# A change to a kernel

A Trainium2 kernel in Tile for eight cores. Each change is traced through the code before it is run; then its result is given, and at the end why.

## The inputs

From the reference program:

~~~python
kernel_name = 'mk_adaln_ffn_d1_seqx_r4_d07a2f'
~~~

The reference program's inputs, by name, type and shape, before any split over the cores:

~~~text
x: bfloat16 [64, 64, 1024]
cond_512: bfloat16 [64, 128]
L0_cond_weights: bfloat16 [4, 64, 64, 3]
L0_cond_biases: bfloat16 [4, 64]
L0_cond_mod_w: bfloat16 [4, 64, 128]
L0_cond_mod_b: bfloat16 [4, 64]
L0_ffn_W_up: bfloat16 [1024, 1024]
L0_ffn_gate_w: bfloat16 [4, 1024]
L0_ffn_expert_bias: bfloat16 [4]
L0_ffn_lora_A: bfloat16 [4, 8, 1024]
L0_ffn_lora_B: bfloat16 [4, 1024, 8]
~~~

## The kernel

This version passes the check below. Lines that stand in the diff are not repeated here, as marked.

~~~python
import math
from concourse import mybir, bass
from concourse.masks import make_identity
from concourse.libnrt import (
    PhysicalAddress, get_dma_mask_from_physical, logical_to_physical_core_id)
F32 = mybir.dt.float32
BF = mybir.dt.bfloat16
H = mybir.dt.float16
U32 = mybir.dt.uint32
ALU = mybir.AluOpType
ACT = mybir.ActivationFunctionType
AX = mybir.AxisListType
B, C, L, NP = 8, 64, 1024, 4
SC = 1.0 / 24.0
EPS = 1e-8
CORES = ("core_a", "core_b", "hbm")
def input_shard_spec():
    return {"x": (CORES, None, None), "cond_512": (CORES, None)}
def kernel(tc, ins, outs):
    nc = tc.nc
    V, S, G, T, SP = nc.vector, nc.scalar, nc.gpsimd, nc.tensor, nc.sync
    x, cond = ins["x"], ins["cond_512"]
    w, bias = ins["L0_cond_weights"], ins["L0_cond_biases"]
    mw, mb = ins["L0_cond_mod_w"], ins["L0_cond_mod_b"]
    wup, gw = ins["L0_ffn_W_up"], ins["L0_ffn_gate_w"]
    eb, la, lb = ins["L0_ffn_expert_bias"], ins["L0_ffn_lora_A"], ins["L0_ffn_lora_B"]
    out = outs[0].rearrange("b t h -> (b t) h")
    with (
# ... lines 29 to 35 stand in the diff
    ):
        lo, hi = slice(0, 64), slice(64, 128)
        half = (lo, hi)
        def bank():
            return PC.tile([128, 512], F32, name="pc")
        DUM = K.tile([1, 8], F32, name="DUM")
        V.memset(DUM[:], 1.0)
        S.sqrt(DUM[:], DUM[:])
        WN = K.tile([128, 2, 64, 3], BF, name="WN")
        SP.dma_start(out=WN[lo], in_=w[0:2].rearrange("t o i k -> o t (i k)"))
        SP.dma_start(out=WN[hi], in_=w[2:4].rearrange("t o i k -> o t (i k)"))
        MW = K.tile([128, 2, 128], BF, name="MW")
        SP.dma_start(out=MW[:], in_=mw.rearrange("l i d -> (l i) d").rearrange("(t p) d -> p t d", t=2))
        CN = K.tile([8, 128], BF, name="CN")
        S.dma_start(out=CN[:], in_=cond[:, :])
        RB = K.tile([8, 64], BF, name="RB")
        S.dma_start(out=RB[0:4], in_=mb[:, :])
        S.dma_start(out=RB[4:8], in_=bias[:, :])
        ZW = K.tile([128, 256], BF, name="ZW")
        V.memset(ZW[:], 0.0)
        XW = K.tile([64, 2, B, 8], BF, name="XW")
        V.memset(XW[:], 0.0)
        IB = K.tile([128, 128], BF, name="IB")
        make_identity(nc, IB[:])
        WR = K.tile([128, 64, 3], BF, name="WR")
        G.dma_start(out=WR[lo], in_=w[2])
        G.dma_start(out=WR[hi], in_=w[0])
        XN = K.tile([128, NP, 1032], BF, name="XN")
        xv = x.rearrange("b c l -> (b c) l").rearrange("(p q) l -> q p l", p=NP)
        G.dma_start(out=XN[:, 0, 4:1028], in_=xv[:, 0])
        G.dma_start(out=XW[:, 0, :, 1:8], in_=x[:, :, 0:7].rearrange("b c l -> c b l"))
        G.dma_start(out=XW[:, 1, :, 0:7], in_=x[:, :, 1017:1024].rearrange("b c l -> c b l"))
        GAN = K.tile([36, 1024], BF, name="GAN")
# ... lines 69 to 74 stand in the diff
        wps = PX.tile([128, 512], F32, name="px")
        def warm(n):
            for _ in range(n):
                T.matmul(wps[:, 0:256], ZW[:, 0:128], ZW[:], start=True, stop=True)
        ONE = K.tile([1, 128], BF, name="ONE")
        V.memset(ONE[:], 1.0)
        V.memset(XN[:, :, 0:4], 0.0)
        V.memset(XN[:, :, 1028:1032], 0.0)
        IH = K.tile([128, 128], H, name="IH")
# ... lines 84 to 91 stand in the diff
        ZMS = [K.tile([128, 128], H, name=f"ZM{i}") for i in range(2)]
        for t in ZMS:
            V.memset(t[:], 0.0)
        CA = K.tile([128, 6, 64], F32, name="CA")
        V.memset(CA[:, 3:6], 0.0)
        XFA = K.tile([128, 2, 64], BF, name="XFA")
        XFB = K.tile([128, 2, 64], BF, name="XFB")
        V.memset(XFA[:], 0.0)
        V.memset(XFB[:], 0.0)
        def win(name, P_, n, dt=H):
            v = n + 1
            s = 8 * v
            t = K.tile([P_, 2 * (s + 1) + 2], dt, name=name)
            V.memset(t[:], 0.0)
            wv = t[:, 1:1 + 2 * s].rearrange("p (w b v) -> p w b v", w=2, b=8)[:, :, :, 0:n - 1]
            rv = (t[:, 0:2 * (s + 1)].rearrange("p (w r) -> p w r", w=2)[:, :, 0:s]
                  .rearrange("p w (b v) -> p w b v", b=8)[:, :, :, 0:n])
            return wv, rv
        X1w, X1r = win("X1", 64, 7)
        Zw, Zr = win("Z", 128, 6)
        Yw, Yr = win("Y", 128, 5)
        LBT = K.tile([128, 1024], BF, name="LBT")
        V.memset(LBT[:], 0.0)
        warm(11)
        SQ = K.tile([128, 2, 64, 3], BF, name="SQ")
        S.activation(out=SQ[:], in_=WN[:], func=ACT.Square)
        MT = K.tile([128, 4, 64], BF, name="MT")
        CT = K.tile([128, 8], BF, name="CT")
        p = bank()
        for u in range(3):
            for k in range(3):
                for r in range(2):
                    n = 2 * u + r
                    ks = [q for q in range(3) if 0 <= n - q <= 3]
                    if k in ks:
                        T.matmul(p[half[r], u * 128:(u + 1) * 128], WN[:, 1, :, k],
                                 (IB if n - k in (0, 3) else I3)[:], start=k == ks[0], stop=k == ks[-1],
                                 skip_group_check=True)
        pv = p[:, 0:384].rearrange("p (u l o) -> p u l o", u=3, l=2)
        W1T = K.tile([128, 3, 64], H, name="W1T")
        W3T = K.tile([128, 3, 64], H, name="W3T")
        S.copy(W3T[:], pv[:, :, 1])
        p = bank()
        for t in range(2):
            T.matmul(p[:, t * 128:(t + 1) * 128], MW[:, t, :], IB[:], start=True, stop=True)
        T.matmul(p[:, 256:264], CN[:], IB[0:8, 0:8], start=True, stop=True)
        V.tensor_copy(out=MT[:].rearrange("p l i -> p (l i)"), in_=p[:, 0:256])
        V.tensor_copy(out=CT[:], in_=p[:, 256:264])
        p = bank()
        for t in range(2):
            for k in range(3):
                T.matmul(p[lo, t * 128:(t + 1) * 128], SQ[:, t, :, k], IB[:], start=k == 0, stop=k == 2)
        QT = K.tile([64, 2, 2, 64], BF, name="QT")
        S.copy(QT[:].rearrange("p t l o -> p (t l o)"), p[lo, 0:256])
        CV = K.tile([128, 6, 64], H, name="CV")
        wk = WN[:, 1].rearrange("p i k -> p k i")
        V.tensor_copy(out=CA[:, 0:3], in_=wk)
# ... lines 149 to 155 stand in the diff
            T.matmul(pr_[r], RB[:], sel, start=True, stop=False, skip_group_check=True)
            for l in range(4):
                T.matmul(pr_[r, l], MT[:, l], CT[:], start=False, stop=l == 3, skip_group_check=True)
        SB = K.tile([128, 8, 8], F32, name="SB")
# ... lines 160 to 166 stand in the diff
        pd = bank()
        for l in (2, 0, 1, 3):
            for r in half:
                T.matmul(pd[r, l * 8:l * 8 + 8], QT[:, l % 2, l // 2], S2[:, l], start=True, stop=True)
        DM = K.tile([128, 4, 8], F32, name="DM")
# ... lines 172 to 237 stand in the diff
                        T.matmul(pf[j][half[s], 64 * o0:64 * (o0 + e1 - e0 + 1)], lhs,
# ... lines 239 to 272 stand in the diff
            t = W.tile([P_, 2, 8, n], F32, name=f"wt{n}")
            V.tensor_tensor(out=t[:], in0=pw, in1=bcast(scale, n), op=ALU.mult)
            if sout is not None:
                u = W.tile([P_, 8], F32, name="wst")
                V.tensor_tensor(out=u[:], in0=ps, in1=scale, op=ALU.mult)
# ... lines 278 to 345 stand in the diff
            T.matmul(pw, wt[:], Zr[:, :, :, o:o + 4], start=n == 0, stop=n == 2)
        for n, wt in enumerate((CF, XFA, XFB)):
# ... lines 348 to 364 stand in the diff
                T.matmul(p[r, 256:264], W3T[:, t], YS[:], start=t == 0, stop=t == 2)
# ... lines 366 to 384 stand in the diff
        OB = [K.tile([128, n], BF, name=f"OB{c}") for c, (_, _, n) in enumerate(chunks)]
        def evac(pr, po):
            XC = W.tile([128, 2, 512], H, name="XC")
            b = 2 * pr
            S.activation(out=XC[:, 0], in_=po[0][:], func=ACT.Identity, bias=ob[:, b:b + 1], scale=osc[:, b:b + 1])
            V.tensor_scalar(out=XC[:, 1], in0=po[1][:], scalar1=osc[:, b + 1:b + 2], scalar2=ob[:, b + 1:b + 2],
                            op0=ALU.mult, op1=ALU.add)
            V.tensor_copy(out=XC[hi, :, 509:512], in_=ET[hi, b:b + 2])
            V.tensor_copy(out=XC[lo, :, 0:3], in_=ET[lo, b:b + 2])
            return XC
        def transp(XC):
            px = PX.tile([128, 2, 4, 128], H, name="px")
            XT = W.tile([128, 2, 4, 2, 64], H, name="XT")
# ... lines 398 to 403 stand in the diff
            return XT
# ... lines 405 to 423 stand in the diff
            T.transpose(pz[:], ZM[:], IH[:])
            ZT = W.tile([128, 128], H, name="ZT")
            V.tensor_copy(out=ZT[:], in_=pz[:])
            return ZT
        def ffn(pf, XT, c0, n, ks):
            for k in ks:
                T.matmul(pf[:, 0:n], XT[:, k // 4, k % 4], WT[:, k, c0:c0 + n], start=k == 0, stop=False)
        def finish_chunk(c, pf, ZT):
            pr, c0, n = chunks[c]
# ... lines 433 to 491 stand in the diff
        ov = out.rearrange("(r p t) h -> p t r h", r=8, p=NP)
        with tc.collective(replica_groups=[list(range(8))], shared_outs=[t[:] for t in LD],
                           sems=len(chunks)) as cc:
            for arm in tc.SwitchCoreId([mybir.EngineType.Pool, mybir.EngineType.SP]):
                rank = arm.logical % 8
                base = arm.logical - rank
                phys = [logical_to_physical_core_id(base + q, arm.node_id_4 & 1, trn_type="TRN2") for q in range(8)]
                if rank:
                    pa = PhysicalAddress.from_phys(phys[0])
                    mask = get_dma_mask_from_physical(arm.pa.phys, phys[0])
                    for c in range(len(chunks)):
                        cc.remote_dma(LD[c][:, rank - 1, :], OB[c][:], remote_sem=cc.sems[c],
                                      pid=pa.pnc, routing_id=pa.rid, dma_engine_mask=mask)
                else:
                    cc.wait_entry_barrier(synchronizes=[t[:] for t in LD])
                    n_inc = sum(bin(get_dma_mask_from_physical(q, phys[0])).count("1") for q in phys[1:])
                    for c, (pr, c0, n) in enumerate(chunks):
                        cs = slice(c0, c0 + n)
                        G.dma_start(out=ov[pr, :, 0, cs], in_=OB[c][:])
                        cc.wait_inc(cc.sems[c], n_inc, acquire=[LD[c][:]])
                        SP.dma_start(out=ov[pr, :, 1:8, cs], in_=LD[c][:])
~~~

## The check

Each version is built for the chip and then run in the instruction-level simulator with its race detector on. The run must end, and the outputs must be finite and agree with the reference within bounds. A version can fail by a data race, a semaphore race, a deadlock, NaN or inf, wrong values, a read of memory that it has not written, or a refusal by the build. The simulator fills memory that was never written with NaN and refuses most reads of bytes that still belong to an earlier tile. Tile gives a tile its slot at its first write; tiles of one tag take their slots in the order in which the code first writes them, while other ready work may be reordered; a deadlock over slots is found when the kernel is built.

## Change 1, to the kernel above

~~~diff
--- before.py
+++ after.py
@@ -29,7 +29,7 @@
         tc.sbuf_pool(name="cst", bufs=1) as K,
         tc.sbuf_pool(name="wrk", bufs=2) as W,
         tc.psum_pool(name="psC", bufs=3) as PC,
-        tc.psum_pool(name="psO", bufs=2) as PO,
+        tc.psum_pool(name="psA", bufs=2) as PA,
         tc.psum_pool(name="psX", bufs=1) as PX,
         tc.psum_pool(name="psF", bufs=2) as PF,
         tc.manual_schedule(),
@@ -69,6 +69,11 @@
         G.dma_start(out=GAN[0:4], in_=gw[:, :])
         G.dma_start(out=GAN[4:36], in_=la.rearrange("e r h -> (e r) h"))
         G.dma_start(out=XN[:, 1, 4:1028], in_=xv[:, 1])
+        LBN = K.tile([128, 4, 8, 8], BF, name="LBN")
+        G.dma_start(out=LBN[:].rearrange("p e t r -> p e (t r)"), in_=lb.rearrange("e (p t) r -> p e (t r)", t=8))
+        EB = K.tile([1, 8], BF, name="EB")
+        V.memset(EB[:], -3.0e38)
+        G.dma_start(out=EB[:, 0:4], in_=eb[:].unsqueeze(0))
         WT = K.tile([128, 8, 1024], BF, name="WT")
         for k in range(8):
             SP.dma_start_transpose(out=WT[:, k, :], in_=wup[:, k * 128:(k + 1) * 128])
@@ -84,8 +89,8 @@
         V.tensor_copy(out=IH[:], in_=IB[:])
         I3 = K.tile([128, 128], BF, name="I3")
         V.tensor_scalar(out=I3[:], in0=IB[:], scalar1=3.0, scalar2=None, op0=ALU.mult)
-        LGS = K.tile([128, 8], F32, name="LGS")
-        V.memset(LGS[:], -3.0e38)
+        GAT = K.tile([128, 8, 40], BF, name="GAT")
+        V.memset(GAT[:, :, 4:8], 0.0)
         AXT = [K.tile([128, 5, 64], H, name=f"AX{i}") for i in range(8)]
         for t in AXT:
             V.memset(t[:, 0:5:4], 0.0)
@@ -149,7 +154,12 @@
         for j, c in ((1, 3.0), (2, 3.0), (3, 1.0)):
             V.scalar_tensor_tensor(out=CA[:, j:j + 3], in0=wk, scalar=c, in1=CA[:, j:j + 3],
                                    op0=ALU.mult, op1=ALU.add)
-        p = PO.tile([128, 512], F32, name="po")
+        V.tensor_copy(out=CV[:], in_=CA[:])
+        IOT = K.tile([128, 4, 8], F32, name="IOT")
+        G.iota(IOT[:], pattern=[[1, 4], [0, 8]], base=0, channel_multiplier=0,
+               allow_small_or_imprecise_dtypes=True)
+        LBP = K.tile([128, 8, 4, 8], BF, name="LBP")
+        p = PA.tile([128, 512], F32, name="pa")
         pr_ = p[:, 0:64].rearrange("p (j b) -> p j b", j=8)
         sel = IB[0:8, 0:8].unsqueeze(2).broadcast_to([8, 8, 8])
         for r in half:
@@ -160,7 +170,7 @@
         V.tensor_copy(out=SB[:], in_=pr_)
         S2 = K.tile([64, 4, 8], BF, name="S2")
         V.tensor_tensor(out=S2[:], in0=SB[lo, 0:4], in1=SB[lo, 0:4], op=ALU.mult)
-        pw_ = PO.tile([128, 512], F32, name="po")
+        pw_ = PA.tile([128, 512], F32, name="pa")
         for k in range(3):
             for r in half:
                 T.matmul(pw_[r, k * 128:(k + 1) * 128], WN[:, 0, :, k], IB[:], start=True, stop=True)
@@ -172,66 +182,76 @@
         V.tensor_scalar(out=DM[:], in0=pd[:, 0:32].rearrange("p (a b) -> p a b", a=4),
                         scalar1=SC * SC, scalar2=EPS, op0=ALU.mult, op1=ALU.add)
         S.sqrt(DM[:], DM[:])
+        WF = K.tile([128, 3, 2, 64], BF, name="WF")
+        S.copy(WF[:].rearrange("p k l o -> p (k l o)"), pw_[:, 0:384])
+        CF = K.tile([128, 2, 64], BF, name="CF")
+        G.tensor_copy(out=CF[lo, 0], in_=WF[lo, 1, 1])
+        G.tensor_copy(out=CF[lo, 1], in_=WF[lo, 0, 1])
+        G.tensor_copy(out=CF[hi, 0], in_=WF[hi, 2, 1])
+        G.tensor_copy(out=CF[hi, 1], in_=WF[hi, 1, 1])
+        G.tensor_copy(out=XFA[hi, 0], in_=WF[hi, 0, 1])
+        G.tensor_copy(out=XFB[lo, 1], in_=WF[lo, 2, 1])
         C2 = K.tile([128, 2, 64], BF, name="C2")
         V.tensor_copy(out=C2[lo], in_=WR[lo, :, 1:3].rearrange("p i k -> p k i"))
         V.tensor_copy(out=C2[hi], in_=WN[hi, 0, :, 0:2].rearrange("p i k -> p k i"))
         V.reciprocal(DM[:, 2], DM[:, 2])
-        warm(7)
+        pgat = bank()
+        for k in range(8):
+            T.matmul(pgat[:, k * 36:(k + 1) * 36], GAN[:, k * 128:(k + 1) * 128], IB[0:36, 0:36],
+                     start=True, stop=True)
+        warm(6)
         def sb2(name, a, b, c, P_=128):
             t = K.tile([P_, 8], F32, name=name)
             V.scalar_tensor_tensor(out=t[:], in0=a, scalar=c, in1=b, op0=ALU.mult, op1=ALU.mult)
             return t
         asc = sb2("asc", DM[:, 2], SB[:, 3], 0.125)
         FS = [K.tile([128, 9, 64], H, name=f"FS{pr}") for pr in range(NP)]
-        def comp_ax(g, eng):
-            for i in range(4):
-                b = 4 * g + i
-                if eng[i] is S:
+        def comp_ax(pr):
+            for i, b in enumerate((2 * pr, 2 * pr + 1)):
+                if i:
                     S.mul(AXT[b][:, 1:4], W3T[:], asc[:, b:b + 1])
                 else:
-                    eng[i].tensor_scalar(out=AXT[b][:, 1:4], in0=W3T[:], scalar1=asc[:, b:b + 1], scalar2=None,
-                                         op0=ALU.mult)
-        def comp_g(g, bk, i2):
-            ii = (2 * i2, 2 * i2 + 1)
-            pgs = [bk() for _ in ii]
-            for i, pg in zip(ii, pgs):
-                T.matmul(pg[:, 0:320], C2[:], AXT[4 * g + i][:], start=True, stop=False, skip_group_check=True)
-            for i, pg in zip(ii, pgs):
-                T.matmul(pg[lo, 128:320], WN[hi, 0, :, 2], AXT[4 * g + i][hi, 1:4], start=False, stop=True,
+                    V.tensor_scalar(out=AXT[b][:, 1:4], in0=W3T[:], scalar1=asc[:, b:b + 1], scalar2=None,
+                                    op0=ALU.mult)
+        def comp_g(pr, bk):
+            pgs = [bk() for _ in range(2)]
+            for i, pg in enumerate(pgs):
+                T.matmul(pg[:, 0:320], C2[:], AXT[2 * pr + i][:], start=True, stop=False, skip_group_check=True)
+            for i, pg in enumerate(pgs):
+                T.matmul(pg[lo, 128:320], WN[hi, 0, :, 2], AXT[2 * pr + i][hi, 1:4], start=False, stop=True,
                          skip_group_check=True)
-                T.matmul(pg[hi, 0:192], WR[lo, :, 0], AXT[4 * g + i][lo, 1:4], start=False, stop=True,
+                T.matmul(pg[hi, 0:192], WR[lo, :, 0], AXT[2 * pr + i][lo, 1:4], start=False, stop=True,
                          skip_group_check=True)
             return pgs
-        def comp_gs(g, i2, pgs):
+        def comp_gs(pr, pgs):
             out_ = []
             for j, pg in enumerate(pgs):
-                i = 2 * i2 + j
-                b = 4 * g + i
-                GS = W.tile([128, 5, 64], H, name=f"GS{i}")
+                GS = W.tile([128, 5, 64], H, name=f"GS{j}")
                 (S.mul if j else V.tensor_scalar_mul)(GS[:].rearrange("p t o -> p (t o)"), pg[:, 0:320],
-                                                      gsc[:, b:b + 1])
+                                                      gsc[:, 2 * pr + j:2 * pr + j + 1])
                 out_.append(GS)
             return out_
-        def comp_h(g, j, GS):
+        def comp_h(pr, GS):
             ph = bank()
             for n, d in enumerate((0, -1, 1)):
                 for s in range(2):
-                    r = half[s ^ j]
+                    r = half[s ^ (pr == 3)]
                     T.matmul(ph[r, 64 * (d + 1):64 * (d + 6)], W1T[:, 1 - d], GS[s][:], start=n == 0,
                              stop=n == 2, skip_group_check=True)
             return ph
-        def comp_hs(g, j, ph):
-            HS = W.tile([128, 7, 64], H, name=f"HS{j}")
-            (V.tensor_scalar_mul if j else S.mul)(HS[:].rearrange("p t o -> p (t o)"), ph[:, 0:448],
-                                                  hsc[:, g, j:j + 1])
+        def comp_hs(pr, ph):
+            HS = W.tile([128, 7, 64], H, name=f"HS{pr % 2}")
+            hf = HS[:].rearrange("p t o -> p (t o)")
+            S.mul(hf[:, 0:192], ph[:, 0:192], hsc[:, pr:pr + 1])
+            V.tensor_scalar_mul(hf[:, 192:448], ph[:, 192:448], hsc[:, pr:pr + 1])
             return HS
-        def comp_f(g, HS, f):
+        def comp_f(prs, HS, f):
             u0, n_u, ks = ((-4, 5, (0, 1, 2)), (1, 4, (2, 1, 0)))[f]
-            pf = [bank() for _ in range(2)]
+            pf = [bank() for _ in prs]
             for n, k in enumerate(ks):
                 e0, e1 = max(u0 - (k - 1), -3), min(u0 + n_u - 1 - (k - 1), 3)
                 o0 = e0 + (k - 1) - u0
-                for j in range(2):
+                for j in range(len(prs)):
                     for s in range(2):
                         rh = s ^ j
                         lhs = WR[hi, :, k] if rh else WN[lo, 0, :, k]
@@ -239,34 +259,13 @@
                                  HS[j][half[rh], e0 + 3:e1 + 4],
                                  start=n == 0, stop=n == 2, skip_group_check=True)
             return pf
-        def comp_fs(g, f, pf):
+        def comp_fs(prs, f, pf):
             u0, n_u = ((-4, 5), (1, 4))[f]
-            for j in range(2):
-                pr = 2 * g + j
+            for j, pr in enumerate(prs):
                 dst = FS[pr][:, u0 + 4:u0 + 4 + n_u].rearrange("p t o -> p (t o)")
                 (S.mul if j ^ f else V.tensor_scalar_mul)(dst, pf[j][:, 0:64 * n_u], fsc[:, pr:pr + 1])
-        pobank = lambda: PO.tile([128, 512], F32, name="po")
+        pabank = lambda: PA.tile([128, 512], F32, name="pa")
         pfbank = lambda: PF.tile([128, 512], F32, name="pf")
-        comp_ax(0, (V, S, V, S))
-        gsc = sb2("gsc", SB[:, 1], SB[:, 2], SC)
-        V.tensor_copy(out=CV[:], in_=CA[:])
-        V.tensor_copy(out=W1T[:], in_=pv[:, :, 0])
-        WF = K.tile([128, 3, 2, 64], BF, name="WF")
-        S.copy(WF[:].rearrange("p k l o -> p (k l o)"), pw_[:, 0:384])
-        g01 = comp_g(0, pfbank, 0)
-        g23 = comp_g(0, bank, 1)
-        V.reciprocal(DM[:, 0:2], DM[:, 0:2])
-        hs0 = sb2("hs0", DM[:, 0], DM[:, 1], SC / 4)
-        GS01 = comp_gs(0, 0, g01)
-        hsc = K.tile([128, 2, 2], F32, name="hsc")
-        hv = hs0[:].rearrange("p (g a) -> p g a", a=4)
-        V.tensor_copy(out=hsc[lo], in_=hv[lo, :, 0:4:3])
-        V.tensor_copy(out=hsc[hi], in_=hv[hi, :, 1:3])
-        GS23 = comp_gs(0, 1, g23)
-        hA = comp_h(0, 0, GS01)
-        fsc = K.tile([128, NP], F32, name="fsc")
-        for s in range(2):
-            V.tensor_scalar(out=fsc[half[s]], in0=SB[half[s], 0, s::2], scalar1=SC, scalar2=None, op0=ALU.mult)
         def bcast(ap, n):
             return ap.unsqueeze(1).unsqueeze(3).broadcast_to([ap.shape[0], 2, 8, n])
         def stage(P_, n, pw, ps, scale, bvec, wv, sout, fix=None):
@@ -278,68 +277,88 @@
             if fix is not None:
                 fix(t)
             if sout is not None:
-                V.tensor_tensor(out=sout, in0=u[:], in1=bvec, op=ALU.add)
-            V.tensor_tensor(out=wv, in0=t[:], in1=bcast(bvec, n), op=ALU.add)
+                E.tensor_tensor(out=sout, in0=u[:], in1=bvec, op=ALU.add)
+            E.tensor_tensor(out=wv, in0=t[:], in1=bcast(bvec, n), op=ALU.add)
         def wview(p, P_, n):
             return p[0:P_, 0:16 * n].rearrange("p (w b n) -> p w b n", w=2, b=8)
+        def evec(name, op, a, b, P_=128, dt=F32):
+            t = K.tile([P_, 8], dt, name=name)
+            if op is None:
+                E.tensor_copy(out=t[:], in_=a)
+            elif isinstance(b, float):
+                E.tensor_scalar(out=t[:], in0=a, scalar1=b, scalar2=None, op0=op)
+            else:
+                E.tensor_tensor(out=t[:], in0=a, in1=b, op=op)
+            return t
+        E = G
+        comp_ax(0)
+        comp_ax(1)
+        V.reciprocal(DM[:, 0:2], DM[:, 0:2])
+        hs0 = sb2("hs0", DM[:, 0], DM[:, 1], SC / 4)
+        gsc = sb2("gsc", SB[:, 1], SB[:, 2], SC)
+        V.tensor_copy(out=W1T[:], in_=pv[:, :, 0])
         XS = K.tile([64, 2, B, 8], H, name="XS")
-        V.tensor_tensor(out=XS[:], in0=XW[:], in1=bcast(SB[lo, 0], 8), op=ALU.mult)
-        c1 = K.tile([64, 8], F32, name="c1")
-        V.tensor_tensor(out=c1[:], in0=SB[lo, 4], in1=DM[lo, 1], op=ALU.mult)
-        d01 = K.tile([64, 8], F32, name="d01")
-        V.tensor_scalar(out=d01[:], in0=hs0[lo], scalar1=4.0, scalar2=None, op0=ALU.mult)
-        X1S = K.tile([64, 8], H, name="X1S")
-        V.tensor_copy(out=X1S[:], in_=c1[:])
-        CF = K.tile([128, 2, 64], BF, name="CF")
-        G.tensor_copy(out=CF[lo, 0], in_=WF[lo, 1, 1])
-        G.tensor_copy(out=CF[lo, 1], in_=WF[lo, 0, 1])
-        G.tensor_copy(out=CF[hi, 0], in_=WF[hi, 2, 1])
-        G.tensor_copy(out=CF[hi, 1], in_=WF[hi, 1, 1])
-        G.tensor_copy(out=XFA[hi, 0], in_=WF[hi, 0, 1])
-        G.tensor_copy(out=XFB[lo, 1], in_=WF[lo, 2, 1])
-        EB = K.tile([1, 4], BF, name="EB")
-        G.dma_start(out=EB[:], in_=eb[:].unsqueeze(0))
-        LBN = K.tile([128, 4, 8, 8], BF, name="LBN")
-        G.dma_start(out=LBN[:].rearrange("p e t r -> p e (t r)"), in_=lb.rearrange("e (p t) r -> p e (t r)", t=8))
-        G.dma_start(out=XN[:, 2:4, 4:1028], in_=xv[:, 2:4])
-        IOT = K.tile([128, 4, 8], F32, name="IOT")
-        G.iota(IOT[:], pattern=[[1, 4], [0, 8]], base=0, channel_multiplier=0,
-               allow_small_or_imprecise_dtypes=True)
-        LBP = K.tile([128, 8, 4, 8], BF, name="LBP")
-        G.tensor_copy(out=LBP[:], in_=LBN[:].rearrange("p e t r -> p t e r"))
-        pL = PO.tile([128, 512], F32, name="po")
+        E.tensor_tensor(out=XS[:], in0=XW[:], in1=bcast(SB[lo, 0], 8), op=ALU.mult)
+        g0 = comp_g(0, pfbank)
+        g1 = comp_g(1, pabank)
+        GS0 = comp_gs(0, g0)
+        hsc = K.tile([128, NP], F32, name="hsc")
+        V.tensor_copy(out=hsc[lo, 0:3], in_=hs0[lo, 0:6:2])
+        V.tensor_copy(out=hsc[hi, 0:3], in_=hs0[hi, 1:6:2])
+        c1 = evec("c1", ALU.mult, SB[lo, 4], DM[lo, 1], 64)
+        d01 = evec("d01", ALU.mult, hs0[lo], 4.0, 64)
+        pL = PX.tile([128, 512], F32, name="px")
         pw = wview(pL, 64, 6)
         for k in range(3):
             T.matmul(pw, WF[lo, k, 0], XS[:, :, :, k:k + 6], start=k == 0, stop=k == 2)
-        hB = comp_h(0, 1, GS23)
         stage(64, 6, pw, None, d01[:], c1[:], X1w, None)
-        HSA = comp_hs(0, 0, hA)
-        HSB = comp_hs(0, 1, hB)
-        g4 = K.tile([128, 8], F32, name="g4")
-        V.tensor_scalar(out=g4[:], in0=gsc[:], scalar1=0.25, scalar2=None, op0=ALU.mult)
-        zb = K.tile([128, 8], F32, name="zb")
-        zq = K.tile([128, 8], F32, name="zq")
-        V.scalar_tensor_tensor(out=zb[:], in0=SB[:, 5], scalar=2.0, in1=SB[:, 2], op0=ALU.mult, op1=ALU.mult)
-        V.tensor_scalar(out=zq[:], in0=zb[:], scalar1=0.125, scalar2=None, op0=ALU.mult)
-        m3 = K.tile([128, 8], F32, name="m3")
-        V.tensor_scalar(out=m3[:], in0=asc[:], scalar1=8.0 * SC, scalar2=None, op0=ALU.mult)
-        b23 = K.tile([128, 8], F32, name="b23")
-        V.tensor_tensor(out=b23[:], in0=SB[:, 6], in1=SB[:, 3], op=ALU.mult)
-        def zfix(t):
-            V.tensor_tensor(out=t[lo, 0, :, 0], in0=t[lo, 0, :, 0], in1=zq[lo], op=ALU.subtract)
-            V.tensor_tensor(out=t[hi, 1, :, 4], in0=t[hi, 1, :, 4], in1=zq[hi], op=ALU.subtract)
-        pL = PO.tile([128, 512], F32, name="po")
+        X1S = evec("X1S", None, c1[:], None, 64, H)
+        h0 = comp_h(0, GS0)
+        GS1 = comp_gs(1, g1)
+        HS0 = comp_hs(0, h0)
+        h1 = comp_h(1, GS1)
+        pL = PX.tile([128, 512], F32, name="px")
         pw, p2 = wview(pL, 128, 5), pL[:, 256:264]
         for d in range(3):
             T.matmul(pw, CV[lo, 4 - 2 * d:6 - 2 * d, :], X1r[:, :, :, d:d + 5], start=d == 0, stop=d == 2)
         for d in range(3):
             T.matmul(p2, CV[lo, 4 - 2 * d:6 - 2 * d, :], X1S[:], start=d == 0, stop=d == 2)
+        g4 = evec("g4", ALU.mult, gsc[:], 0.25)
+        zb0 = evec("zb0", ALU.mult, SB[:, 5], 2.0)
+        zb = evec("zb", ALU.mult, zb0[:], SB[:, 2])
+        zq = evec("zq", ALU.mult, zb[:], 0.125)
+        def zfix(t):
+            E.tensor_tensor(out=t[lo, 0, :, 0], in0=t[lo, 0, :, 0], in1=zq[lo], op=ALU.subtract)
+            E.tensor_tensor(out=t[hi, 1, :, 4], in0=t[hi, 1, :, 4], in1=zq[hi], op=ALU.subtract)
         ZS = K.tile([128, 8], H, name="ZS")
         stage(128, 5, pw, p2, g4[:], zb[:], Zw, ZS[:], zfix)
-        f0 = comp_f(0, (HSA, HSB), 0)
-        comp_fs(0, 0, f0)
-        f1 = comp_f(0, (HSA, HSB), 1)
-        comp_fs(0, 1, f1)
+        m3 = evec("m3", ALU.mult, asc[:], 8.0 * SC)
+        b23 = evec("b23", ALU.mult, SB[:, 6], SB[:, 3])
+        G.tensor_copy(out=LBP[:], in_=LBN[:].rearrange("p e t r -> p t e r"))
+        E.tensor_copy(out=hsc[lo, 3:4], in_=hs0[lo, 7:8])
+        E.tensor_copy(out=hsc[hi, 3:4], in_=hs0[hi, 6:7])
+        fsc = K.tile([128, NP], F32, name="fsc")
+        for s in range(2):
+            V.tensor_scalar(out=fsc[half[s]], in0=SB[half[s], 0, s::2], scalar1=SC, scalar2=None, op0=ALU.mult)
+        fa = comp_f((0,), (HS0,), 0)
+        fb = comp_f((0,), (HS0,), 1)
+        comp_fs((0,), 0, fa)
+        comp_fs((0,), 1, fb)
+        HS1 = comp_hs(1, h1)
+        fa = comp_f((1,), (HS1,), 0)
+        comp_fs((1,), 0, fa)
+        def apply_mm(pr, us, po):
+            for u in us:
+                for s in range(2):
+                    r = half[s]
+                    for h in range(2):
+                        T.matmul(po[s][64 * h:64 * h + 64, :], FS[pr][r, u, :],
+                                 XN[r, pr, u + 512 * h:u + 512 * h + 512], start=u == 0, stop=u == 8)
+        po = [pfbank() for _ in range(2)]
+        apply_mm(0, range(0, 2), po)
+        fb = comp_f((1,), (HS1,), 1)
+        comp_fs((1,), 1, fb)
+        apply_mm(0, range(2, 4), po)
         pL = PX.tile([128, 512], F32, name="px")
         pw, p2 = wview(pL, 128, 4), pL[:, 256:264]
         for n, (wt, o) in enumerate(((CF, 1), (XFA, 0), (XFB, 2))):
@@ -348,17 +367,15 @@
             T.matmul(p2, wt[:], ZS[:], start=n == 0, stop=n == 2)
         YS = K.tile([128, 8], H, name="YS")
         stage(128, 4, pw, p2, m3[:], b23[:], Yw, YS[:])
-        def apply_mm(pr, us, po):
-            for u in us:
-                for s in range(2):
-                    r = half[s]
-                    for h in range(2):
-                        T.matmul(po[s][64 * h:64 * h + 64, :], FS[pr][r, u, :],
-                                 XN[r, pr, u + 512 * h:u + 512 * h + 512], start=u == 0, stop=u == 8)
-        po = [pobank() for _ in range(2)]
-        apply_mm(0, range(0, 6), po)
-        comp_ax(1, (V, S, V, S))
-        p = bank()
+        V.reciprocal(DM[:, 3], DM[:, 3])
+        osc = evec("osc", ALU.mult, DM[:, 3], SC)
+        e8 = evec("e8", ALU.mult, osc[:], 0.125)
+        apply_mm(0, range(4, 8), po)
+        comp_ax(2)
+        comp_ax(3)
+        S.copy(GAT[:, :, 0:4], pgat[:, 0:288].rearrange("p (k n) -> p k n", k=8)[:, :, 0:4])
+        S.copy(GAT[:, :, 8:40], pgat[:, 0:288].rearrange("p (k n) -> p k n", k=8)[:, :, 4:36])
+        p = PX.tile([128, 512], F32, name="px")
         for h in range(2):
             r = half[h]
             for t in range(3):
@@ -366,19 +383,15 @@
             for t in range(3):
                 T.matmul(p[r, 0:24].rearrange("p (b n) -> p b n", b=8), W3T[:, t], Yr[:, h, :, t:t + 3],
                          start=t == 0, stop=t == 2)
-        V.reciprocal(DM[:, 3], DM[:, 3])
-        osc = K.tile([128, 8], F32, name="osc")
-        V.tensor_scalar(out=osc[:], in0=DM[:, 3], scalar1=SC, scalar2=None, op0=ALU.mult)
-        e8 = K.tile([128, 8], F32, name="e8")
-        V.tensor_scalar(out=e8[:], in0=osc[:], scalar1=0.125, scalar2=None, op0=ALU.mult)
         ob = K.tile([128, 8], F32, name="ob")
         V.tensor_tensor(out=ob[:], in0=p[:, 256:264], in1=e8[:], op=ALU.mult)
+        E.tensor_tensor(out=ob[:], in0=ob[:], in1=SB[:, 7], op=ALU.add)
         ET = K.tile([128, 8, 3], F32, name="ET")
         b3 = lambda a: a.unsqueeze(2).broadcast_to([128, 8, 3])
         V.tensor_tensor(out=ET[:], in0=p[:, 0:24].rearrange("p (b n) -> p b n", b=8), in1=b3(e8[:]), op=ALU.mult)
-        V.tensor_tensor(out=ob[:], in0=ob[:], in1=SB[:, 7], op=ALU.add)
-        V.tensor_tensor(out=ET[:], in0=ET[:], in1=b3(SB[:, 7]), op=ALU.add)
-        apply_mm(0, range(6, 9), po)
+        E.tensor_tensor(out=ET[:], in0=ET[:], in1=b3(SB[:, 7]), op=ALU.add)
+        apply_mm(0, range(8, 9), po)
+        G.dma_start(out=XN[:, 2:4, 4:1028], in_=xv[:, 2:4])
         chunks = []
         for pr in range(NP):
             chunks += [(pr, 0, 512)] + ([(pr, 512, 512)] if pr < NP - 1 else [(pr, 512, 256), (pr, 768, 256)])
@@ -398,6 +411,7 @@
             for s in range(2):
                 for q in range(4):
                     T.transpose(px[:, s, q, :], XC[:, s, 128 * q:128 * q + 128], IH[:])
+            for s in range(2):
                 (S.copy if s else V.tensor_copy)(
                     XT[:, :, :, s, :].rearrange("p h q o -> p q h o"),
                     px[:, s].rearrange("p q (h o) -> p q h o", h=2))
@@ -405,19 +419,18 @@
         def gate(pr, XT):
             pg = bank()
             for k in range(8):
-                T.matmul(pg[:, 0:36], XT[:, k // 4, k % 4], GAT[:, k], start=k == 0, stop=False,
+                T.matmul(pg[:, 0:40], XT[:, k // 4, k % 4], GAT[:, k], start=k == 0, stop=False,
                          skip_group_check=True)
-            T.matmul(pg[:, 0:4], ONE[:], EB[:], start=False, stop=True, skip_group_check=True)
-            V.tensor_copy(out=LGS[:, 0:4], in_=pg[:, 0:4])
+            T.matmul(pg[:, 0:8], ONE[:], EB[:], start=False, stop=True, skip_group_check=True)
             m8 = W.tile([128, 8], F32, name="m8")
             i8 = W.tile([128, 8], U32, name="i8")
-            V.max(m8[:], LGS[:])
-            V.max_index(i8[:], m8[:], LGS[:])
+            V.max(m8[:], pg[:, 0:8])
+            V.max_index(i8[:], m8[:], pg[:, 0:8])
             ix = W.tile([128, 1], F32, name="ix")
             V.tensor_copy(out=ix[:], in_=i8[:, 0:1])
             ZM = ZMS[pr % 2]
             V.scalar_tensor_tensor(out=ZM[:, 0:32], in0=IOT[:].rearrange("p e r -> p (e r)"), scalar=ix[:],
-                                   in1=pg[:, 4:36], op0=ALU.is_equal, op1=ALU.mult)
+                                   in1=pg[:, 8:40], op0=ALU.is_equal, op1=ALU.mult)
             return ZM
         def ztr(ZM):
             pz = PC.tile([128, 128], H, name="pc")
@@ -433,59 +446,61 @@
             T.matmul(pf[:, 0:n], ZT[:], LBT[:, c0:c0 + n], start=False, stop=True)
             V.tensor_tensor(out=OB[c][:], in0=pf[:, 0:n], in1=XN[:, pr, 4 + c0:4 + c0 + n], op=ALU.add)
         XC = evac(0, po)
-        g01 = comp_g(1, pfbank, 0)
-        g23 = comp_g(1, bank, 1)
-        GS01 = comp_gs(1, 0, g01)
+        po = [pabank() for _ in range(2)]
+        apply_mm(1, range(0, 5), po)
         XT = transp(XC)
-        GS23 = comp_gs(1, 1, g23)
-        p = bank()
-        for k in range(8):
-            T.matmul(p[:, k * 36:(k + 1) * 36], GAN[:, k * 128:(k + 1) * 128], IB[0:36, 0:36],
-                     start=True, stop=True)
-        GAT = K.tile([128, 8, 36], BF, name="GAT")
-        S.copy(GAT[:], p[:, 0:288].rearrange("p (k n) -> p k n", k=8))
-        hA = comp_h(1, 0, GS01)
-        HSA = comp_hs(1, 0, hA)
-        hB = comp_h(1, 1, GS23)
+        apply_mm(1, range(5, 9), po)
         lbv = LBT[0:32].rearrange("p (q t) -> p q t", t=8)
         for pr in range(NP):
             last = pr == NP - 1
             ZM = gate(pr, XT)
             if pr == 0:
-                HSB = comp_hs(1, 1, hB)
+                XC = evac(1, po)
+                for h in range(2):
+                    p = bank()
+                    for t in range(4):
+                        T.matmul(p[0:32, t * 128:(t + 1) * 128], LBP[:, h * 4 + t], IB[:], start=True, stop=True)
+                    S.copy(lbv[:, :, 4 * h:4 * h + 4].rearrange("p q t -> p t q"),
+                           p[0:32, :].rearrange("p (t q) -> p t q", t=4))
             c = 2 * pr
             pf0 = pfbank()
             ffn(pf0, XT, 0, 512, range(0, 5))
             ZT = ztr(ZM)
             ffn(pf0, XT, 0, 512, range(5, 8))
             if pr == 0:
-                for h in range(2):
-                    p = bank()
-                    for t in range(4):
-                        T.matmul(p[0:32, t * 128:(t + 1) * 128], LBP[:, h * 4 + t], IB[:], start=True, stop=True)
-                    S.copy(lbv[:, :, 4 * h:4 * h + 4].rearrange("p q t -> p t q"),
-                           p[0:32, :].rearrange("p (t q) -> p t q", t=4))
-                f0 = comp_f(1, (HSA, HSB), 0)
-                comp_fs(1, 0, f0)
+                g2 = comp_g(2, bank)
+                GS2 = comp_gs(2, g2)
             finish_chunk(c, pf0, ZT)
-            if not last:
-                po = [pobank() for _ in range(2)]
+            if pr == 1:
+                fb = comp_f((2, 3), (HS2, HS3), 1)
+                comp_fs((2, 3), 1, fb)
+            if 1 <= pr < NP - 1:
+                po = [pabank() for _ in range(2)]
                 apply_mm(pr + 1, range(9), po)
                 XC = evac(pr + 1, po)
-                if pr == 0:
-                    f1 = comp_f(1, (HSA, HSB), 1)
-                    comp_fs(1, 1, f1)
+            if not last:
                 pf1 = pfbank()
                 ffn(pf1, XT, 512, 512, range(0, 5))
                 XTn = transp(XC)
+                if pr == 0:
+                    h2 = comp_h(2, GS2)
+                    HS2 = comp_hs(2, h2)
                 ffn(pf1, XT, 512, 512, range(5, 8))
+                if pr == 0:
+                    g3 = comp_g(3, bank)
+                    GS3 = comp_gs(3, g3)
                 finish_chunk(c + 1, pf1, ZT)
                 XT = XTn
+                if pr == 0:
+                    h3 = comp_h(3, GS3)
+                    HS3 = comp_hs(3, h3)
+                    fa = comp_f((2, 3), (HS2, HS3), 0)
+                    comp_fs((2, 3), 0, fa)
             else:
                 pf1 = pfbank()
                 ffn(pf1, XT, 512, 256, range(8))
                 finish_chunk(c + 1, pf1, ZT)
-                pf2 = pobank()
+                pf2 = pabank()
                 ffn(pf2, XT, 768, 256, range(8))
                 finish_chunk(c + 2, pf2, ZT)
         LD = [K.tile([128, 7, n], BF, name=f"LD{c}") for c, (_, _, n) in enumerate(chunks)]
~~~

### Trace

1. Hunks in order.
- Pool `PO` becomes `PA` (tag "pa", 2 banks). With PC 3, PX 1 and PF 2 the total stays 8 banks.
- `LBN` and `EB` move up. `EB` becomes [1, 8], preset to -3.0e38.
- `LGS` goes. `GAT` becomes [128, 8, 40], with columns 4:8 zeroed.
- `CV`, `IOT`, `LBP`, `WF` and `CF` move up. `pgat = bank()` is new, and `warm(7)` becomes `warm(6)`.
- `comp_*` run per pair `pr`; `hsc` becomes [128, 4].
- `stage` tails and small vectors run on `E = G`; the three `pL` and the edge `p` take tag "px".
- `apply_mm(0)` is split into pieces, and the XN[2:4] load moves late.
- `transp` issues all transposes before its copies. `gate` reads 40 columns, with the maximum taken from PSUM.
- The main loop spreads pairs 2 and 3 through trips 0 and 1.

2. Pair indexing. Does `hsc` match the half that each batch sits in? `comp_h` writes half `s ^ (pr == 3)`. For pr 0 to 2, s=0 is in lo with batch 2pr, and `hsc[lo, 0:3] = hs0[lo, 0:6:2]` gives 0, 2, 4. The hi half gets 1, 3, 5. For pr 3, s=0 (batch 6) is in hi and s=1 (batch 7) in lo; `hs0[lo, 7:8]` and `hs0[hi, 6:7]` agree. `comp_f` uses `rh = s ^ j`: with prs (0,) or (1,) j is 0, so no swap; with (2, 3) j=1 is pair 3, so the swap applies. Output half[s] then holds batch 2pr+s, which is what `fsc[half[s]]` from `s::2` scales.

3. Coverage of `FS`. Part 0 writes u 0:5 and part 1 writes 5:9. Pair 0 has both before `apply_mm(0, range(0, 2))`. Pair 1 has its second part before `apply_mm(1, range(0, 5))`. Pairs 2 and 3 get part 0 at the end of trip 0 and part 1 in trip 1, before `apply_mm(2)`. The pieces 0-2, 2-4, 4-8, 8-9 make nine, with start at 0 and stop at 8. The matmuls between them write other banks, so no start flag clears po's bits.

4. PSUM contents of `comp_h`: d=0 starts over columns 64:384, d=-1 writes 0:320 and d=1 writes 128:448. The starting matmul clears the bits of the whole bank on its own quadrants, so columns 0:64 and 384:448 are overwritten, as the Trainium skill's page "PSUM — Partial Sum Buffer" states. All 448 columns are written. `comp_hs` reads 0:192 on ScalarE and 192:448 on VectorE, together covering HS. Both engines read one bank, which would collide if unordered, but Tile orders same-bank pairs of two engines within one tile. The regrouped copies in `transp` rest on the same ordering.

5. PC slots, early part. The order is pv, MT/CT, QT, pd, pgat, h0, h1, fa, fb and so on. pd takes the MT bank and pgat the QT bank after `S.copy(QT...)`. h0 takes the bank of pd or pv; pv ends at the `W1T` copy, which stands before h0 and waits on no later PE work. pgat is held until the two `GAT` copies, so two banks remain for everything in between.

6. Can `fb` of pair 0 get a bank? At its first write pgat, h1 and fa may all be live, and fb would make four. fa is freed by `comp_fs((0,), 0, fa)`, with j^f = 0, hence on VectorE. That instruction is written after fb's matmuls but on another queue. It needs only fa's matmuls, which precede fb on PE, and `fsc`. VectorE work ahead of it (stage 2's multiply, HS0) depends on pL and h0, also earlier on PE. ScalarE then reads fb before HS1's first piece. No cycle exists among the per-engine orders; fb waits for VectorE's read of fa. The printed line `tc.manual_schedule()` would break this if it forced one total order over all engines.

7. Pair 1: HS1 frees h1, fa takes a bank and `comp_fs` frees it. fb comes after the `comp_fs` for fa, so at most pgat, fa and fb are live: three. That fits.

8. PC in trip 0: pg, then two `LBP` banks, then pz. pz needs pg freed by the VectorE `ZM` instruction, queued before evac's VectorE work. `g2` takes two banks, freed by the ScalarE `lbv` copies or the ZT copy. h2 follows GS2. `g3` follows HS2, h3 follows GS3, and the two `comp_f` banks follow HS3. In trip 1 pg and pz are freed before the pair of banks for part 1. Each freeing read stands before the next demand, or on a queue that does not wait for it.

9. PX (one bank): wps is last written by `warm(6)`; then pL three times, edge p, and px per transp. Each pL is read by VectorE in `stage` before the next is written. The edge p is read by `ob` and `ET` on VectorE; only later additions from SBUF run on GpSimd. PA: p, pw_, g1's two, po of pairs 1 to 3, then pf2; the frees are SB, the WF copy, GS1 and the evacs. PF: g0, po of pair 0, then pf0 and pf1. All are freed in order.

10. GpSimd and PSUM. Does any `E.` operand lie in PSUM? XS reads XW and SB; evec reads SB, DM, gsc, asc, osc, hs0 and c1; `stage` keeps `in0=pw` and `in0=ps` on `V` and gives GpSimd only t, u, bvec and, through `zfix`, zq. `ob` and `ET` are SBUF tiles. GpSimd touches no PSUM. GpSimd-to-GpSimd chains stay on their own partitions, and Tile supplies the waits. `E = G` is bound before the first call of stage or evec.

11. Gate. pgat has 36 columns per k: 0:4 go to GAT 0:4 and 4:36 go to GAT 8:40, and columns 4:8 are zero. The last matmul adds EB to 0:8, so 4:8 become about -3.0e38, which bf16 holds finitely. `V.max` and `V.max_index` then see the same eight values that LGS held. The index pair's inputs are exempt from the one-PSUM-input rule, and the ZM instruction has one PSUM input, `pg[:, 8:40]`. Index and lora columns agree with IOT.

12. First writes of moved names. CV is copied after the three additions into CA. WF follows pw_'s matmuls; CF, XFA and XFB follow WF and the memsets. XFA and XFB are read only by stages 3 and 4. LBP is copied from LBN before trip 0. EB's DMA of 0:4 follows its memset. XN[2:4] is loaded before `apply_mm(2)` and touches only columns 4:1028, clear of the padding memsets. DM[:, 0:2] is inverted before hs0 and c1, and DM[:, 3] before osc. d01 = 4·hs0, zb = 2·SB5·SB2 and m3 keep their former formulas.

13. Space: GAT grows by 128 bytes per partition while GS2 and GS3, 640 bytes each with two buffers, disappear. Growth elsewhere is a few small vectors.

14. Weighing: no fault stands. The riskiest spot is the fourth PC tile, fb of pair 0; it is closed by `comp_fs((0,), 0, fa)` on VectorE, which waits for nothing after fb. The remaining doubt is a build-time slot deadlock there, should the schedule be totally ordered. The forecast is a pass.

Verdict before the run: it passes the check (chance of passing: 76 in 100).

### Result

The version passed the check.

## Why change 1 passed

A near version was refused by the build:

~~~text
ValueError: I-373 (InstTensorTensor): ins[0], tensor 'px_368', is in PSUM, which the Pool engine (nc.gpsimd) cannot read or write, and the compiler refuses it. Issue this instruction on nc.vector or nc.scalar, or give it a tensor in SBUF
~~~

From that version to this one:

~~~diff
--- before.py
+++ after.py
@@ -271,8 +271,8 @@
         def stage(P_, n, pw, ps, scale, bvec, wv, sout, fix=None):
             t = W.tile([P_, 2, 8, n], F32, name=f"wt{n}")
-            E.tensor_tensor(out=t[:], in0=pw, in1=bcast(scale, n), op=ALU.mult)
+            V.tensor_tensor(out=t[:], in0=pw, in1=bcast(scale, n), op=ALU.mult)
             if sout is not None:
                 u = W.tile([P_, 8], F32, name="wst")
-                E.tensor_tensor(out=u[:], in0=ps, in1=scale, op=ALU.mult)
+                V.tensor_tensor(out=u[:], in0=ps, in1=scale, op=ALU.mult)
             if fix is not None:
                 fix(t)
@@ -385,9 +385,9 @@
                          start=t == 0, stop=t == 2)
         ob = K.tile([128, 8], F32, name="ob")
-        E.tensor_tensor(out=ob[:], in0=p[:, 256:264], in1=e8[:], op=ALU.mult)
+        V.tensor_tensor(out=ob[:], in0=p[:, 256:264], in1=e8[:], op=ALU.mult)
         E.tensor_tensor(out=ob[:], in0=ob[:], in1=SB[:, 7], op=ALU.add)
         ET = K.tile([128, 8, 3], F32, name="ET")
         b3 = lambda a: a.unsqueeze(2).broadcast_to([128, 8, 3])
-        E.tensor_tensor(out=ET[:], in0=p[:, 0:24].rearrange("p (b n) -> p b n", b=8), in1=b3(e8[:]), op=ALU.mult)
+        V.tensor_tensor(out=ET[:], in0=p[:, 0:24].rearrange("p (b n) -> p b n", b=8), in1=b3(e8[:]), op=ALU.mult)
         E.tensor_tensor(out=ET[:], in0=ET[:], in1=b3(SB[:, 7]), op=ALU.add)
         apply_mm(0, range(8, 9), po)
~~~

The easiest place to break is the edge path, which this change splits between two engines. `E = G` makes every `E.` instruction a Pool one, while `pw`, `ps` and the edge `p` are PSUM tiles of tag "px". Within `stage`, the change moves to Pool only the tails, `sout` from `u` and `bvec` and `wv` from `t` and `bvec`, and, through `fix`, the two subtractions of `zq` from `t` in `zfix`, all in SBUF. The reads of PSUM stay on VectorE: `V.tensor_tensor(out=t[:], in0=pw, ...)`, `V.tensor_tensor(out=u[:], in0=ps, ...)`, and the products into `ob` and `ET`. For `ob` and `ET`, only the additions of `SB[:, 7]` to SBUF tiles go to `E`.

The near version had `E` on exactly those four products. Its build stopped at an InstTensorTensor whose `ins[0]`, 'px_368', is in PSUM. The message does not say which of the four; the `t` product of the first `stage` call is likely, as it is the first written. The rule is in the message, and the Trainium skill's page "PSUM — Partial Sum Buffer" agrees: GpSimd cannot touch PSUM.

The next risk is PC's three banks when pair 0's `fb` is first written: `pgat`, `h1` and `fa` may hold them. `comp_fs((0,), 0, fa)` runs on VectorE and needs nothing later than `fb`, so it frees one. The build found no deadlock there.

The trace in hindsight. Step 10 decided it: it sorted the `E.` operands into SBUF or PSUM (its list for `evec` omits `zb0` and `zb`, both SBUF tiles) and kept `in0=pw` and `in0=ps` on `V`, the line that the near version crosses.

Four steps hold false words. Step 12 says that XFA and XFB are read "only by stages 3 and 4"; only the third stage reads them, and the edge matmuls after it use `W3T`. Step 11 says that `V.max` sees "the same eight values that LGS held"; the four padding values are now -3.0e38 rounded to bf16, where LGS held it in fp32, which does not change the winner. Step 13 says "GAT grows by 128 bytes per partition"; 8 × 4 × 2 gives 64 (640 against 576). Step 1 says that "the three `pL`" take tag "px" as part of the change; two move, since the third `pL = PX.tile(...)` is an unchanged line.

The pass settles the doubt of steps 6 and 14: no slot deadlock arises at pair 0's `fb` under the schedule built. How `tc.manual_schedule()` orders the engines was a guess. Chip behaviour: not run.

To carry over. When part of a helper moves to the Pool engine, check every operand of each moved instruction for a PSUM tile, following parameters such as `pw` and `ps` back to their pool; products that read PSUM must stay on VectorE or ScalarE.
